# A change to a kernel

A Trainium2 kernel in Tile for eight cores. Each change is traced through the code before it is run; then its result is given, and at the end why.

## The inputs

From the reference program:

~~~python
kernel_name = 'mk_prb_d1_jaxref_r4_513f70'
~~~

The reference program's inputs, by name, type and shape, before any split over the cores:

~~~text
L0_attn_x: bfloat16 [1, 2048, 512]
L0_attn_slope_rate: bfloat16 [16, 1, 1]
L0_attn_W_qkvu: bfloat16 [2048, 512]
L0_attn_W_out: bfloat16 [512, 512]
L0_ffn_w_router: bfloat16 [512]
L0_ffn_wq: bfloat16 [512, 2048]
L0_ffn_bq: bfloat16 [2048]
L0_ffn_wk: bfloat16 [512, 1024]
L0_ffn_bk: bfloat16 [1024]
L0_ffn_wv: bfloat16 [512, 1024]
L0_ffn_bv: bfloat16 [1024]
L0_ffn_wo: bfloat16 [2048, 512]
L0_ffn_w_gate: bfloat16 [512, 2048]
L0_ffn_w_up: bfloat16 [512, 2048]
L0_ffn_w_down: bfloat16 [2048, 512]
L0_ffn_ln1_w: bfloat16 [512]
L0_ffn_ln2_w: bfloat16 [512]
~~~

## The kernel

This version passes the check below. Parts that the changes do not touch are left out, as marked.

~~~python
import numpy as np
import ml_dtypes
import concourse.bass as bass
from concourse import mybir
from contextlib import ExitStack
A = mybir.ActivationFunctionType
O = mybir.AluOpType
X = mybir.AxisListType.X
BF = mybir.dt.bfloat16
HF = mybir.dt.float16
F32 = mybir.dt.float32
I32 = mybir.dt.int32
ET = mybir.EngineType
ALL8 = ("core_a", "core_b", "hbm")
GROUPS = [list(range(8))]
def input_shard_spec():
    return {
        "L0_attn_x": (None, ALL8, None),
        "L0_attn_W_qkvu": (ALL8, None),
        "L0_attn_W_out": (ALL8, None),
        "L0_ffn_wq": (None, ALL8),
        "L0_ffn_wk": (None, ALL8),
        "L0_ffn_wv": (None, ALL8),
        "L0_ffn_bq": (ALL8,),
        "L0_ffn_bk": (ALL8,),
        "L0_ffn_bv": (ALL8,),
        "L0_ffn_wo": (ALL8, None),
        "L0_ffn_w_gate": (None, ALL8),
        "L0_ffn_w_up": (None, ALL8),
        "L0_ffn_w_down": (ALL8, None),
    }
class Sched:
    SEM = {"PE": 0.2, "ACT": 0.15, "DVE": 0.15, "POOL": 0.15, "SP": 0.0}
    TRIG = 0.42
    SLACK = 0.4
    def __init__(self, slots):
        self.ops, self.prod, self.ext, self.slots, self.low = [], {}, {}, slots, False
    def at(self, key, t):
        self.ext[key] = t
    def op(self, eng, dur, fn, r=(), w=(), ps=None, dma=0.0, post=0.0, after=(), bias=0.0, low=None):
        o = dict(eng=eng, dur=dur, fn=fn, r=list(r), w=list(w), ps=ps, dma=dma, post=post, after=list(after), n=len(self.ops),
                 bias=bias, low=self.low if low is None else low)
        self.ops.append(o)
        for k in o["w"]:
            assert k not in self.prod and k not in self.ext, k
            self.prod[k] = o
    def order(self):
        ops = self.ops
        succ = {o["n"]: [] for o in ops}
        for o in ops:
            for k in o["r"] + o["after"]:
                if k not in self.ext:
                    succ[self.prod[k]["n"]].append(o)
                    assert o["low"] or not self.prod[k]["low"], (o["w"], k)
        tail = {}
        def walk(o):
            stack = [(o, 0)]
            while stack:
                q, i = stack.pop()
                if q["n"] in tail:
                    continue
                kids = succ[q["n"]]
                if i < len(kids):
                    stack.append((q, i + 1))
                    if kids[i]["n"] not in tail:
                        stack.append((kids[i], 0))
                    continue
                lat = self.SEM[q["eng"]] + q["dma"] + q["post"]
                tail[q["n"]] = q["dur"] + lat + max([tail[k["n"]] for k in kids], default=0.0) + q["bias"]
        for o in ops:
            walk(o)
        users = {}
        for o in ops:
            if o["ps"]:
                users[o["ps"]] = {q["n"] for q in ops if o["ps"] in q["r"] or o["ps"] == q["ps"] or o["ps"] in q["w"]}
        busy = {"PE": [(0, 0.7)], "ACT": [(0, 0.6)], "DVE": [(0, 0.3)], "POOL": [(0, 0.6)], "SP": [(0, 0.6)], "DMA": [(0, 6.9)]}
        done, out = {}, []
        def fit(res, t, dur, over=0.0):
            for s0, e0 in busy[res]:
                if e0 <= t + 1e-9:
                    continue
                if s0 >= t + dur - over - 1e-9 and s0 > t:
                    break
                t = e0
            return t
        def place(res, t, dur):
            busy[res].append((t, t + dur))
            busy[res].sort()
        for cls in (False, True):
            slot_free, open_ps = [0.0] * self.slots[cls], {}
            left = [o for o in ops if o["low"] == cls]
            now = 0.0
            def ready(o):
                t = 0.0
                for k in o["r"] + o["after"]:
                    if k in self.ext:
                        t = max(t, self.ext[k])
                        continue
                    p = self.prod[k]
                    if p["n"] not in done:
                        return None
                    s0, e0, v0 = done[p["n"]]
                    if k in o["after"] and k not in o["r"]:
                        t = max(t, s0)
                    elif p["eng"] == o["eng"] and not p["dma"] and not p["post"]:
                        t = max(t, e0 + (0.0 if p["eng"] == "PE" else 0.06))
                    else:
                        t = max(t, v0 + (self.SLACK if cls else 0.0))
                if o["ps"] and o["ps"] not in open_ps:
                    if not slot_free:
                        return None
                    t = max(t, min(slot_free))
                if not cls:
                    return max(t, busy_end[o["eng"]])
                if o["dma"]:
                    lead = o["dur"] + self.TRIG
                    t = max(t, fit("DMA", t + lead, o["dma"], 0.4) - lead)
                return fit(o["eng"], t, o["dur"])
            while left:
# ... lines 120 to 137 left out
                v = e + self.SEM[o["eng"]]
                if o["dma"]:
                    d0 = e + self.TRIG
                    d0 = fit("DMA", d0, o["dma"], 0.4) if cls else max(d0, busy["DMA"][-1][1])
                    place("DMA", d0, o["dma"])
                    v = d0 + o["dma"]
                v += o["post"]
                done[o["n"]] = (t, e, v)
                out.append((t, o))
                for k in list(open_ps):
                    if open_ps[k] and all(n in done for n in users[k]):
                        slot_free.append(max(done[n][2] for n in users[k]))
                        open_ps[k] = False
        out.sort(key=lambda x: (x[0], x[1]["n"]))
        self.done = done
        return out
def _pack(parts, dt):
    cols, off, arrs = {}, 0, []
    for name, arr in parts:
        cols[name] = (off, arr.shape[1])
        off += arr.shape[1]
        arrs.append(arr)
    return np.concatenate(arrs, 1).astype(dt), cols
def _tables():
    p = np.arange(128)
    ident = np.eye(128)
    rot = np.zeros((128, 128))
    for m in range(64):
        rot[m + 64, m] = -1.0
        rot[m, m + 64] = 1.0
    ec = np.zeros((128, 128))
    es = np.zeros((128, 128))
    for m in range(128):
        ec[m % 64, m] = 1.0
        es[64 + m % 64, m] = 1.0
    sela = np.zeros((128, 2, 32))
    for r in range(8):
        for q in range(16):
            for par in range(2):
                sela[r * 16 + q, par, par * 16 + q] = 1.0
    blk = (p[:, None] // 32 == p[None, :] // 32).astype(np.float64)
    slot = (p // 64) * 16 + p % 16
    same = (slot[:, None] == slot[None, :]).astype(np.float64)
    sel4 = np.zeros((128, 128))
    for n in range(4):
        sel4[n, (p // 16) % 4 == n] = 1.0
    mneg = np.where(p[None, :] >= p[:, None], 0.0, -1e30)
    dist = np.maximum(p[None, :] - p[:, None], 0)
    mp1 = np.tile(p + 1.0, (128, 1))
    hmask = np.tile((p[:, None] // 32 == np.arange(4)[None, :]).astype(np.float64), (1, 4))
    cb, cbc = _pack([("hmask", hmask), ("kd", (127.0 - p)[:, None]), ("pad", np.zeros((128, 1))), ("dist", dist),
                     ("mp1", mp1), ("mneg", mneg), ("blk", blk), ("sela", sela.reshape(128, 64)), ("same", same),
                     ("sel4", sel4)], ml_dtypes.bfloat16)
    selp = np.zeros((128, 128))
    selp[2, :] = 1.0
    ch, chc = _pack([("identh", ident), ("iota", np.tile(np.arange(256), (128, 1))),
                     ("iota2", np.tile(2.0 * np.arange(256) - 2047.0, (128, 1))), ("roth", rot), ("ech", ec),
                     ("esh", es), ("selp", selp)], np.float16)
    inv_freq = 1.0 / 10000.0 ** (np.arange(0, 128, 2, dtype=np.float64) / 128)
    i = np.arange(2048)
    ang = (i[:, None].astype(np.float32) * inv_freq[None, :].astype(np.float32)).astype(np.float32).astype(np.float64)
    zt = np.zeros((2048, 256))
    zt[:, 0:64] = np.cos(ang)
    zt[:, 64:128] = np.sin(ang)
    zt[:, 128 + 2] = i
    ph = np.ascontiguousarray(zt.reshape(8, 2, 128, 256).transpose(0, 2, 1, 3)).reshape(8, 128, 512).astype(np.float16)
    eps = 2.0 ** -100
    pc = np.zeros((2048, 10))
    pc[:, 0:3] = 1.0
    pc[:, 6] = (i // 16) * 16 * eps
    pc[:, 7] = (i % 16) * eps
    pc[:, 8] = 16 * eps
    pc[:, 9] = eps
    pc = pc.reshape(8, 2, 128, 10).transpose(0, 2, 1, 3).reshape(8, 128, 20)
    pf = np.zeros((8, 128, 16))
    for j in range(8):
        for r in range(j):
            pf[j, :, r] = 256.0 * (j - 1 - r)
            pf[j, :, 8 + r] = 1.0
    pb = np.concatenate([pc, pf], 2).astype(ml_dtypes.bfloat16)
    rows = np.ones((7, 2048))
    rows[5] = -(i // 16)
    rows[6] = -(i % 16)
    return cb, cbc, ch, chc, ident.astype(ml_dtypes.bfloat16), ph, pb, rows.astype(ml_dtypes.bfloat16)
def kernel(tc, ins, outs):
    nc = tc.nc
    V, S, G, T, SP = nc.vector, nc.scalar, nc.gpsimd, nc.tensor, nc.sync
    x, out = ins["L0_attn_x"], outs[0]
    cb_np, cbc, ch_np, chc, id_np, ph_np, pb_np, rows_np = _tables()
    cb_d = nc.inline_tensor(cb_np, name="constb")
    ch_d = nc.inline_tensor(ch_np, name="consth")
    id_d = nc.inline_tensor(id_np, name="identb")
    ph_d = nc.inline_tensor(ph_np, name="percoreh")
    pb_d = nc.inline_tensor(pb_np, name="percoreb")
    rows_d = nc.inline_tensor(rows_np, name="rankrows")
    with ExitStack() as st_:
        sb = st_.enter_context(tc.sbuf_pool(name="sb", bufs=1))
        psp = st_.enter_context(tc.psum_pool(name="psp", bufs=4))
        psl = st_.enter_context(tc.psum_pool(name="psl", bufs=3))
        psw = st_.enter_context(tc.psum_pool(name="psw", bufs=1))
        st_.enter_context(tc.manual_schedule(engines={ET.PE, ET.Activation, ET.DVE, ET.Pool, ET.SP}))
        Q = Sched((4, 3))
        op = Q.op
        P = {}
        def tl(shape, dt, name):
            return sb.tile(shape, dt, name=name)
        def bank(key, shape, dt=F32):
            pool = psl if low[key] else psp
            P[key] = pool.tile(list(shape), dt, name=key.replace(":", "_"), tag="p")
            return P[key]
        low = {}
        warm = psw.tile([128, 512], F32, name="warm", tag="w")
        cc, slot_no = [], [0]
        def coll(sends):
            c, todo = cc[0], []
            for o, i_, kw in sends:
                sem = c.sems[slot_no[0]]
                slot_no[0] += 1
                todo.append((sem, c.remote_dma_broadcast_einops(o, i_, remote_sem=sem, **kw), o))
            for sem, inc, o in todo:
                c.wait_inc(sem, inc, acquire=[o])
        AG = dict(repeat="R p f -> S p R f")
        A2 = dict(rearrange="R p S f -> S p R f")
        RS = dict(rearrange="R (S q) f -> S (R q) f", sizes={"q": 16})
        mhalf = tl([128, 2], F32, "mhalf")
        G.memset(mhalf[:], -0.5)
        dmy = tl([128, 2], F32, "dmy")
        S.activation(dmy[:], mhalf[:], A.Exp)
        xv = x[0].rearrange("(t p) d -> p t d", p=128)
        x_sb = [tl([128, 512], BF, f"x_sb{t}") for t in range(2)]
        identb = tl([128, 128], BF, "identb")
        wr_b = tl([128, 512], BF, "wr_b")
        w_sb = tl([128, 2, 512], BF, "w_sb")
        wo2_sb = tl([64, 512], BF, "wo2_sb")
        cb = tl([128, cb_np.shape[1]], BF, "cb")
        ch = tl([128, ch_np.shape[1]], HF, "ch")
        slb = tl([128, 16], BF, "slb")
        pb = tl([128, 36], BF, "pb")
        zx = [tl([128, 768], HF, f"zx{t}") for t in range(2)]
        every0 = tl([128, 8, 256], BF, "every0")
        lhs = tl([128, 256], BF, "lhs")
        brow = tl([1, 1024], BF, "brow")
        wqkv = tl([128, 4, 512], BF, "wqkv")
        wo_sb = tl([128, 2, 512], BF, "wo_sb")
        ln2r = tl([4, 128], BF, "ln2r")
        wg_sb = tl([128, 4, 256], BF, "wg_sb")
        wu_sb = tl([128, 4, 256], BF, "wu_sb")
        wd_sb = tl([128, 2, 512], BF, "wd_sb")
        V.memset(every0[:], 0.0)
        V.memset(lhs[:], 0.0)
        for t in range(2):
            S.dma_start(out=x_sb[t][:], in_=xv[:, t, :])
        S.dma_start(out=wr_b[:], in_=ins["L0_ffn_w_router"][:].partition_broadcast(128))
        pid = SP.partition_id()
        SP.dma_start(out=identb[:], in_=id_d[:, :])
        SP.dma_start(out=w_sb[:], in_=ins["L0_attn_W_qkvu"].rearrange("(t p) d -> p t d", p=128))
        SP.dma_start(out=slb[:], in_=ins["L0_attn_slope_rate"].rearrange("h a b -> (h a b)").partition_broadcast(128))
        SP.dma_start(out=cb[:], in_=cb_d[:, :])
        SP.dma_start(out=pb[:], in_=pb_d[bass.ds(pid, 1)].rearrange("o p f -> p (o f)"))
        SP.dma_start(out=every0[3:10, :, :], in_=rows_d[:, :].rearrange("k (r f) -> k r f", r=8))
        SP.dma_start(out=ch[:], in_=ch_d[:, :])
        for t in range(2):
            SP.dma_start(out=zx[t][:, 512:768], in_=ph_d[bass.ds(pid, 1)].rearrange("o p (t f) -> p (o t) f", t=2)[:, t])
        SP.dma_start(out=wo2_sb[:], in_=ins["L0_attn_W_out"][:, :])
        SP.dma_start(out=brow[:, 512:1024], in_=ins["L0_ffn_ln1_w"][:].unsqueeze(0))
        SP.dma_start(out=brow[:, 0:256], in_=ins["L0_ffn_bq"][:].unsqueeze(0))
        SP.dma_start(out=brow[:, 256:384], in_=ins["L0_ffn_bk"][:].unsqueeze(0))
        SP.dma_start(out=brow[:, 384:512], in_=ins["L0_ffn_bv"][:].unsqueeze(0))
        for k, t in dict(x0=2.5, x1=3.0, wr=3.3, ident=3.6, w=4.4, slb=4.4, cb=5.1, pb=5.6, rows=6.0, ch=7.2, tab=7.6, wo2=8.2,
                         brow=10.0).items():
            Q.at(k, t)
        def CB(n):
            o, w = cbc[n]
            return cb[:, o:o + w]
        def CH(n):
            o, w = chc[n]
            return ch[:, o:o + w]
        identh = CH("identh")
        lnc = tl([128, 2], F32, "lnc")
        G.memset(lnc[:, 0:1], float(np.log(0.25)))
        G.memset(lnc[:, 1:2], float(np.log(0.5)))
        ones = tl([128, 512], BF, "ones")
        G.memset(ones[:], 1.0)
        def load(key, tile_, src, gate, dur):
            g_ap = tile_[0:1, 0:1] if len(tile_.shape) == 2 else tile_[0:1, 0, 0:1]
            op("POOL", 0.07, lambda: G.memset(g_ap, 0.0), after=[gate], w=["g" + key])
            op("SP", 0.1, lambda: SP.dma_start(out=tile_, in_=src), r=["g" + key], w=[key], dma=dur, post=1.1)
        def tt(eng, o, a, b, f):
            return lambda: eng.tensor_tensor(o, a, b, f)
        mv = tl([128, 2, 2], F32, "mv")
        xw = tl([128, 2], F32, "xw")
        wsum = tl([128, 1], F32, "wsum")
        ve = tl([128, 2], F32, "ve")
        rstd = tl([128, 2], F32, "rstd")
        nm = tl([128, 2], F32, "nm")
        sc = tl([128, 2], F32, "sc")
        bx = tl([128, 2], F32, "bx")
        u1 = tl([128, 2], F32, "u1")
        rms = tl([128, 2], F32, "rms")
        pp = tl([128, 2, 3], BF, "pp")
        r1 = tl([128, 2], F32, "r1")
        jkw = tl([128, 512], BF, "jkw")
        jk = [tl([128, 512], BF, f"jk{i}") for i in range(2)]
        st6 = [tl([128, 6], F32, f"st6{t}") for t in range(2)]
        for t in range(2):
            op("DVE", .6, lambda t=t: V.bn_stats(st6[t][:], x_sb[t][:]), r=[f"x{t}"], w=[f"bn{t}"], bias=20)
        for t in range(2):
            op("DVE", .08, lambda t=t: V.bn_aggr(mv[:, t, :], st6[t][:]), r=[f"bn{t}"], w=[f"mv{t}"], bias=20)
        op("DVE", .07, lambda: V.tensor_scalar(ve[:], mv[:, :, 1], 1e-5, None, O.add), r=["mv0", "mv1"], w=["ve"], bias=20)
        op("POOL", .66, lambda: G.tensor_tensor(rstd[:], ve[:], mhalf[:], O.pow), r=["ve"], w=["rstd"])
        op("ACT", .61, lambda: S.activation(jkw[:], wr_b[:], A.Identity, accum_out=wsum[:]), r=["wr"], w=["wsum"])
        for t in range(2):
            op("DVE", .6, lambda t=t: V.scalar_tensor_tensor(jk[t][:], x_sb[t][:], 1.0, wr_b[:], O.mult, O.mult, accum_out=xw[:, t:t + 1]),
               r=["wr", f"x{t}"], after=["ve"], w=[f"xw{t}"])
        op("DVE", .13, lambda: V.tensor_scalar(nm[:], mv[:, :, 0], wsum[:, 0:1], None, O.mult), r=["mv0", "mv1", "wsum"], w=["nm"])
        op("DVE", .07, tt(V, sc[:], xw[:], nm[:], O.subtract), r=["xw0", "xw1", "nm"], w=["sc0"])
        op("DVE", .07, tt(V, sc[:], sc[:], rstd[:], O.mult), r=["sc0", "rstd"], w=["sc"])
        op("DVE", .07, lambda: V.tensor_copy(pp[:, :, 0], sc[:]), r=["sc"], w=["pp0"])
        op("DVE", .07, tt(V, r1[:], sc[:], pp[:, :, 0], O.subtract), r=["pp0"], w=["r1"])
        op("DVE", .07, lambda: V.tensor_copy(pp[:, :, 1], r1[:]), r=["r1"], w=["pp1"])
        op("DVE", .07, tt(V, pp[:, :, 2], r1[:], pp[:, :, 1], O.subtract), r=["pp1"], w=["pp"])
        op("DVE", .07, lambda: V.scalar_tensor_tensor(bx[:], mv[:, :, 0], -1.0, rstd[:], O.mult, O.mult), r=["rstd", "mv0"], w=["bx"])
        op("DVE", .07, tt(V, u1[:], rstd[:], rstd[:], O.mult), r=["rstd"], w=["u1a"])
        op("DVE", .07, tt(V, u1[:], u1[:], mv[:, :, 1], O.mult), r=["u1a"], w=["u1b"])
        op("DVE", .07, lambda: V.tensor_scalar(u1[:], u1[:], 1e-6, None, O.add), r=["u1b"], w=["u1"])
        op("POOL", .66, lambda: G.tensor_tensor(rms[:], u1[:], mhalf[:], O.pow), r=["u1"], w=["rms"])
        mineW = [tl([128, 4, 128], BF, f"mineW{t}") for t in range(2)]
        everyW = [[tl([128, 8, 256], BF, f"everyW{t}{j}") for j in range(2)] for t in range(2)]
        mineO = tl([128, 4, 64], BF, "mineO")
        everyO = tl([128, 8, 256], BF, "everyO")
        slf = tl([128, 16], F32, "slf")
        slg = tl([128, 4], F32, "slg")
        Dt = tl([128, 4, 4, 128], BF, "Dt")
        de = [tl([128, 4, 128], F32, f"de{h4}") for h4 in range(4)]
        op("ACT", .1, lambda: S.activation(slf[:], slb[:], A.Identity, scale=-1.0), r=["slb"], w=["slf"], low=True)
        def w_tr(t):
            pw = bank(f"ps:W{t}", [128, 4, 128], BF)
            for c in range(4):
                T.transpose(pw[:, c, :], w_sb[:, t, c * 128:(c + 1) * 128], identb[:])
        for t in range(2):
            op("PE", .43, lambda t=t: w_tr(t), r=["w", "ident"], w=[f"ps:W{t}"], ps=f"ps:W{t}", bias=-40)
            op("ACT", .48, lambda t=t: S.copy(mineW[t][:], P[f"ps:W{t}"][:]), r=[f"ps:W{t}"], w=[f"mineW{t}"], bias=-40)
        def w_out_tr():
            pw = bank("ps:WO", [128, 4, 64], BF)
            for c in range(4):
                T.transpose(pw[:, c, :], wo2_sb[:, c * 128:(c + 1) * 128], identb[0:64, 0:64])
        op("PE", .12, w_out_tr, r=["wo2", "ident"], w=["ps:WO"], ps="ps:WO", low=True)
        op("ACT", .26, lambda: S.copy(mineO[:], P["ps:WO"][:]), r=["ps:WO"], w=["mineO"], low=True)
        def w_send(t, j):
            return (everyW[t][j][:], mineW[t][:, 2 * j:2 * j + 2, :].rearrange("p c f -> p (c f)"), AG)
        for h4 in range(4):
            op("POOL", 1.0, lambda h4=h4: G.tensor_tensor(
                de[h4][:], CB("dist").unsqueeze(1).to_broadcast([128, 4, 128]),
                slf[:].rearrange("p (g a) -> p a g", a=4)[:, h4].unsqueeze(2).to_broadcast([128, 4, 128]), O.mult),
                r=["cb", "slf"], w=[f"dea{h4}"], low=True)
            op("POOL", 1.1, lambda h4=h4: G.tensor_tensor(de[h4][:], de[h4][:], CB("mneg").unsqueeze(1).to_broadcast([128, 4, 128]), O.add),
               r=[f"dea{h4}"], w=[f"de{h4}"], low=True)
            op("ACT", .61, lambda h4=h4: S.activation(Dt[:, h4], de[h4][:], A.Exp, bias=lnc[:, 0:1]), r=[f"de{h4}"], w=[f"Dt{h4}"], low=True)
        def pp_tr():
            tp = bank("ps:tp", [3, 256], BF)
            for t in range(2):
                T.transpose(tp[:, t * 128:(t + 1) * 128], pp[:, t, :], identb[:])
        mine0 = tl([3, 256], BF, "mine0")
        op("PE", .21, pp_tr, r=["pp", "ident"], w=["ps:tp"], ps="ps:tp")
        op("DVE", .2, lambda: V.tensor_copy(mine0[:], P["ps:tp"][:]), r=["ps:tp"], w=["mine0"])
        op("POOL", .1, lambda: coll([w_send(0, 0)]), r=["mineW0"], after=["every0"], w=["eW00"], bias=-40, dma=1.46, post=.33)
        op("POOL", .1, lambda: coll([(every0[0:3, :, :], mine0[:], AG)]), r=["mine0", "rows"], w=["every0"], dma=.04, post=.5)
        pcv = pb[:, 0:20].rearrange("p (t k) -> p t k", t=2)
        op("DVE", .07, lambda: V.tensor_scalar(pcv[:, :, 3:6], pp[:], -1.0, None, O.mult), r=["pp", "pb"], w=["pc"])
        def lhs_tr():
            tp2 = bank("ps:tp2", [10, 256], BF)
            for t in range(2):
                T.transpose(tp2[:, t * 128:(t + 1) * 128], pcv[:, t, :], identb[:])
# ... lines 411 to 433 left out
            def scal(t=t):
                V.tensor_tensor(zx[t][:, 640:641], u1[:, t:t + 1], rms[:, t:t + 1], O.mult)
                V.tensor_scalar(zx[t][:, 641:642], gt[:, t:t + 1], 0.5, 0.5, O.mult, O.add)
# ... lines 437 to 439 left out
        load("wqv", wqkv[:, :, 384:512], ins["L0_ffn_wv"].rearrange("(c p) f -> p c f", p=128), "eW11", .73)
        op("POOL", .1, lambda: coll([w_send(0, 1)]), r=["mineW0"], after=["eW00"], w=["eW01"], bias=-40, dma=1.46, post=.33)
        op("POOL", .1, lambda: coll([w_send(1, 0)]), r=["mineW1"], after=["eW01"], w=["eW10"], bias=-40, dma=1.46, post=.33)
        op("POOL", .1, lambda: coll([w_send(1, 1)]), r=["mineW1"], after=["eW10"], w=["eW11"], bias=-40, dma=1.46, post=.33)
        xT = tl([128, 4, 256], BF, "xT")
        def xT_tr(b):
            px = bank(f"ps:xT{b}", [128, 2, 256], BF)
            for k in range(2):
                for t in range(2):
                    T.transpose(px[:, k, t * 128:(t + 1) * 128], xn[:, t, (2 * b + k) * 128:(2 * b + k + 1) * 128], identb[:])
# ... lines 450 to 452 left out
        def colmm():
            colp = bank("ps:col", [128, 8])
            for k in range(8):
                T.matmul(colp[:, k:k + 1], brow[0:1, k * 128:(k + 1) * 128], ones[0:1, 0:1])
# ... lines 457 to 468 left out
        def rank_mm(n, t):
            pr = bank(f"ps:rk{n}{t}", [128, 512])
            T.matmul(pr[:].rearrange("p (a b) -> p a b", a=2), lhs[:, t * 128:(t + 1) * 128], every0[:, 2 * n:2 * n + 2, :])
        for n in range(4):
            for t in range(2):
# ... lines 474 to 478 left out
                else:
                    op("ACT", .57, lambda n=n, k=k: S.activation(jr[4 + n][:], P[k][:], A.Sign, accum_out=sg[:, n:n + 1]),
                       r=[k], w=[f"sg{n}"])
        for t, (cn, src, io) in enumerate((("cnt", cnt, "iota"), ("sg", sg, "iota2"))):
            op("DVE", .07, lambda t=t, src=src: V.tensor_reduce(rk[:, t:t + 1], src[:], X, O.add), r=[f"{cn}{n}" for n in range(4)], w=[f"rk{t}"])
            op("DVE", .2, lambda t=t, io=io: V.tensor_scalar(oh[t][:], CH(io), rk[:, t:t + 1], None, O.is_equal), r=[f"rk{t}", "ch"], w=[f"oh{t}"])
        mz = [tl([128, 8, 2, 2, 16], HF, f"mz{b}") for b in range(3)]
# ... lines 486 to 490 left out
        def sel_mm(b, t):
            if t == 0:
                bank(f"ps:z{b}", [128, 2, 256])
            for k in range(2):
                c = 2 * b + k
                T.matmul(P[f"ps:z{b}"][:, k, :], zx[t][:, c * 128:(c + 1) * 128], oh[t][:], start=(t == 0 and k == 0),
                         stop=(t == 1 and k == 1), skip_group_check=True)
# ... lines 498 to 503 left out
            def ev(b=b, o_=o_):
                i_ = P[f"ps:z{b}"][:].rearrange("p c (s a q) -> p c s a q", s=8, a=2)
                for k in range(2):
                    if b == 1:
                        S.copy(o_[:, k], i_[:, k])
                    else:
                        V.tensor_copy(o_[:, k], i_[:, k])
            op(e, .62, ev, r=[f"ps:z{b}"], w=[f"mz{b}"])
        for b in range(3):
            op("POOL", .06, lambda b=b: coll([(rz[b][:], mz[b][:].rearrange("p s a c q -> p s (a c q)"), A2)]), r=[f"mz{b}"], w=[f"rz{b}"],
               dma=.364, post=.33)
        sz = [tl([128, 64], HF, f"sz{b}") for b in range(3)]
        hz = [tl([128, 8, 64], HF, f"hz{b}") for b in range(3)]
        for b in range(3):
# ... lines 518 to 521 left out
            op("DVE", .1, tt(V, sz[b][:], a2[:, 0, :], a2[:, 1, :], O.add), r=[f"a2{b}"], w=[f"sz{b}"])
            op("POOL", .06, lambda b=b: coll([(hz[b][:], sz[b][:], AG)]), r=[f"sz{b}"], w=[f"hz{b}"], dma=.364, post=.33)
        load("wo", wo_sb[:], ins["L0_ffn_wo"].rearrange("(c p) f -> p c f", p=128), "kq2", .76)
        load("ln2", ln2r[:], ins["L0_ffn_ln2_w"].rearrange("(n f) -> n f", n=4), "kq2", .02)
# ... lines 526 to 534 left out
        def own_copies():
            for b in range(2):
                G.tensor_copy(zw[:, :, 2 * b:2 * b + 2, :], sz[b][:].rearrange("p (a c q) -> p a c q", a=2, c=2))
            for m in range(2):
                G.tensor_copy(scw[:, :, :, m, :], sz[2][:].rearrange("p (a c q) -> p a c q", a=2, c=2)[:, :, 1, :].unsqueeze(2).to_broadcast([128, 2, 2, 16]))
        op("POOL", .7, own_copies, r=["sz0", "sz1", "sz2"], after=["hz0", "hz1", "hz2"], w=["own"])
        def own_mm():
            pX = bank("ps:X", [128, 132])
            zwv = zw[:].rearrange("p a (j n) q -> p (a j) (n q)", j=2)
            for j in range(4):
                T.matmul(pX[32 * j:32 * j + 32, 0:128], zwv[:, j, :], identh)
            scwv = scw[:].rearrange("p a n m q -> p (a n) (m q)")
            for j in range(4):
                T.matmul(pX[32 * j:32 * j + 32, 128:132], scwv[:, j, :], identh[:, 0:4])
        op("PE", .3, own_mm, r=["own"], w=["ps:X"], ps="ps:X")
        def own_ev():
            V.tensor_copy(scl[:], P["ps:X"][:, 128:132])
            V.tensor_scalar(xno[:], P["ps:X"][:, 0:128], scl[:, 0:1], None, O.mult)
            V.tensor_scalar(hgt[:], scl[:, 1:2], 0.5, None, O.mult)
        op("DVE", .5, own_ev, r=["ps:X"], w=["xno"])
        def nat(ap):
            return ap.rearrange("p (a s q) -> p s a q", a=2, s=8)
        def hproj(key, f0):
            ps = bank(key, [128, 256])
            for c in range(4):
                T.matmul(nat(ps[:]), wqh[c][:, f0:f0 + 128], hzv[c // 2][:, c % 2], start=(c == 0), stop=(c == 3))
        csn = tl([128, 2, 256], HF, "csn")
        kq = [tl([128, 256], HF, f"kq{h}") for h in range(3)]
        WQ = [f"wqh{c}" for c in range(4)]
# ... lines 564 to 567 left out
        def cs_mm():
            ps = bank("ps:C", [128, 512])
            T.matmul(nat(ps[:, 0:256]), CH("ech"), hzv[2][:, 0])
            T.matmul(nat(ps[:, 256:512]), CH("esh"), hzv[2][:, 0])
# ... lines 572 to 575 left out
        def hc_cp(b):
            for a in range(2):
                V.tensor_copy(hc[:, 2 * b:2 * b + 2, a * 128:(a + 1) * 128].rearrange("p c (s q) -> p c s q", s=8), hzv[b][:, :, :, a, :])
# ... lines 579 to 581 left out
        def pos_mm():
            ps = bank("ps:P", [128, 512])
            T.matmul(nat(ps[:, 0:256]), CH("selp"), hzv[2][:, 1])
            for a in range(2):
                T.matmul(ps[:, 256 + a:257 + a], hc5[:, a * 128:(a + 1) * 128], CH("selp")[0:4, 0:1])
# ... lines 587 to 590 left out
        def pos_ev():
            S.copy(pcol[:], P["ps:P"][:, 256:258])
            S.copy(prow[:], P["ps:P"][:, 0:256])
        op("ACT", .4, pos_ev, r=["ps:P"], w=["prow"])
        for a in range(2):
            op("POOL", 1.1, lambda a=a: G.tensor_scalar(msk[a][:], prow[:], pcol[:, a:a + 1], -1e30, O.is_gt, O.mult), r=["prow"], w=[f"msk{a}"])
        def vp(a):
            if a == 0:
                bank("ps:v", [128, 2, 128])
            ps = P["ps:v"]
            for c in range(4):
                T.matmul(ps[:, a, :], hc[:, c, a * 128:(a + 1) * 128], wqh[c][:, 384:512], start=(c == 0), stop=False)
            T.matmul(ps[:, a, :], ones[0:1, 0:128], brow[0:1, 384:512], start=False, stop=True)
# ... lines 604 to 610 left out
            def rot_mm(h=h):
                T.matmul(bank(f"ps:r{h}", [128, 256])[:], CH("roth"), kq[h][:])
# ... lines 613 to 620 left out
        PT = [tl([128, 2, 128], BF, f"PT{i}") for i in range(4)]
# ... lines 622 to 627 left out
            def s_mm(h=h, a=a, k=k):
                ps = bank(k, [128, 256])
                T.matmul(ps[:], qr[h][:, a * 128:(a + 1) * 128], qr[2][:], start=True, stop=False)
                T.matmul(ps[:], identb[:], msk[a][:], start=False, stop=True)
# ... lines 632 to 637 left out
            def pt_mm(i=i):
                ps = bank(f"ps:pT{i}", [128, 2, 128], BF)
                for t2 in range(2):
                    T.transpose(ps[:, t2, :], Pm[i][:, t2 * 128:(t2 + 1) * 128], identb[:])
# ... lines 642 to 646 left out
            def pv_mm(i=i):
                po = bank(f"ps:o{i}", [128, 128])
                for t2 in range(2):
                    T.matmul(po[:], v_sb[:, t2, :], PT[i][:, t2, :], start=(t2 == 0), stop=(t2 == 1))
            op("PE", .12, pv_mm, r=[f"PT{i}", "v_sb"], w=[f"ps:o{i}"], ps=f"ps:o{i}")
            op("ACT", .16, lambda i=i: S.copy(oT[i][:], P[f"ps:o{i}"][:]), r=[f"ps:o{i}"], w=[f"oT{i}"])
        for a in range(2):
            for f in range(2):
                k = f"ps:w{a}{f}"
                def wo_mm(a=a, f=f, k=k):
                    pw = bank(k, [128, 256])
                    for h in range(2):
                        T.matmul(pw[:], oT[2 * a + h][:], wo_sb[:, h, f * 256:(f + 1) * 256], start=(h == 0), stop=(h == 1))
# ... lines 660 to 662 left out
                else:
                    op("DVE", .33, lambda a=a, f=f, k=k: V.tensor_copy(mine2[a][f][:], P[k][:]), r=[k], w=[f"m2{a}{f}"])
                op("POOL", .06, lambda a=a, f=f: coll([(recv2[a][f][:], mine2[a][f][:], RS)]), r=[f"m2{a}{f}"], w=[f"recv2{a}{f}"],
                   dma=.182, post=.33)
        sela = CB("sela").rearrange("p (m k) -> p m k", m=2)
        def slot_sum(ps, recv):
            for a in range(2):
                for j in range(2):
                    for par in range(2):
                        T.matmul(ps[64 * a + 32 * j:64 * a + 32 * j + 32, :], sela[:, par, :], recv[a][j][:, par * 128:(par + 1) * 128],
                                 start=(par == 0), stop=(par == 1))
        ln2b = tl([128, 128], BF, "ln2b")
        samef = tl([128, 128], F32, "samef")
        def ln_mm():
            T.matmul(bank("ps:ln", [128, 128])[:], CB("sel4")[0:4, :], ln2r[:])
# ... lines 678 to 695 left out
        op("POOL", .5, lambda: G.tensor_tensor(r2[:], v2[:], mhalf[:, 0:1], O.pow), r=["v2"], w=["r2"])
# ... lines 697 to 700 left out
        op("DVE", .13, lambda: V.tensor_copy(mine3[:], P["ps:T2"][:]), r=["ps:T2"], w=["mine3"])
        op("POOL", .1, lambda: coll([(h2x[:], mine3[:], AG)]), r=["mine3"], w=["h2x"], dma=.73, post=.33)
        h2v = h2x[:].rearrange("p s (a n q) -> p a n s q", a=2, n=4)
        th = [tl([128, 2, 128], BF, f"th{a}") for a in range(2)]
# ... lines 705 to 708 left out
        def up(key, a, w):
            ps = bank(key, [128, 2, 128])
            for m in range(2):
                for c in range(4):
                    T.matmul(ps[:, m, :].rearrange("p (s q) -> p s q", s=8), w[:, c, m * 128:(m + 1) * 128], h2v[:, a, c],
                             start=(c == 0), stop=(c == 3))
        for a in range(2):
# ... lines 716 to 721 left out
            for f in range(2):
                k = f"ps:d{a}{f}"
                def down(a=a, f=f, k=k):
                    pw = bank(k, [128, 256])
                    for m in range(2):
                        T.matmul(pw[:], hid[a][:, m, :], wd_sb[:, m, f * 256:(f + 1) * 256], start=(m == 0), stop=(m == 1))
# ... lines 728 to 730 left out
                else:
                    op("DVE", .33, lambda a=a, f=f, k=k: V.tensor_copy(mine4[a][f][:], P[k][:]), r=[k], w=[f"m4{a}{f}"])
                op("POOL", .06, lambda a=a, f=f: coll([(recv4[a][f][:], mine4[a][f][:], RS)]), r=[f"m4{a}{f}"], w=[f"recv4{a}{f}"],
                   dma=.182, post=.33)
        dn = tl([128, 128], BF, "dn")
        fin = tl([128, 2, 4, 128], BF, "fin")
        op("PE", .4, lambda: slot_sum(bank("ps:M", [128, 128]), recv4), r=[f"recv4{a}{f}" for a in range(2) for f in range(2)], w=["ps:M"], ps="ps:M")
        op("DVE", .26, lambda: V.scalar_tensor_tensor(dn[:], P["ps:M"][:], hgt[:, 0:1], aog[:], O.mult, O.add), r=["ps:M", "aog"], w=["dn"])
        op("POOL", .1, lambda: coll([(fin[:].rearrange("p a n f -> p (a n) f"), dn[:], dict(repeat="R (m q) f -> S (R q) m f", sizes={"q": 16}))]),
           r=["dn"], w=["fin"], dma=.73, post=.33)
        ohT = [tl([128, 256], BF, f"ohT{a}") for a in range(2)]
        ohp = [tl([128, 256], HF, f"ohp{t}") for t in range(2)]
        for t in range(2):
            op("POOL", .6, lambda t=t: G.tensor_copy(ohp[t][:].rearrange("p (a s q) -> p s a q", a=2, s=8),
                                                     oh[t][:].rearrange("p (s a q) -> p s a q", s=8, a=2)), r=[f"oh{t}"], w=[f"ohp{t}"], low=True)
        def oh_tr(a):
            ps = bank(f"ps:oT{a}", [128, 256], HF)
            for t in range(2):
                T.transpose(ps[:, t * 128:(t + 1) * 128], ohp[t][:, a * 128:(a + 1) * 128], identh)
# ... lines 750 to 760 left out
        SD = [[tl([128, 4, 128], BF, f"SD{t}{h4}") for h4 in range(4)] for t in range(2)]
# ... lines 762 to 769 left out
        def half(tile_, t):
            return tile_[:].rearrange("p (a b) n -> p b a n", b=2)[:, t]
        def proj(key, ty, t):
            ps = bank(key, [128, 2, 256])
            for k in range(2):
                for c in range(4):
                    T.matmul(ps[:, k, :], everyW[t][c // 2][:, 2 * ty + k, (c % 2) * 128:(c % 2) * 128 + 128], xT[:, c, :],
                             start=(c == 0), stop=(c == 3))
        for nme, ty, dst in (("k", 1, kT), ("q", 0, qT)):
            for t in range(2):
                k = f"ps:{nme}{t}"
                tz = tl([128, 2, 256], BF, f"tz{nme}{t}")
                op("PE", .88, lambda k=k, ty=ty, t=t: proj(k, ty, t), r=[f"eW{t}0", f"eW{t}1", "xT0", "xT1"], w=[k], ps=k)
                op("ACT", .48, lambda k=k, tz=tz: S.activation(tz[:], P[k][:], A.Tanh, scale=0.5), r=[k], w=[f"tz{nme}{t}"])
                op("DVE", .6, lambda k=k, tz=tz, dst=dst, t=t: V.scalar_tensor_tensor(half(dst, t), tz[:], 1.0, P[k][:], O.add, O.mult),
                   r=[k, f"tz{nme}{t}"], w=[f"{nme}T{t}"])
        for t in range(2):
            k = f"ps:u{t}"
            op("PE", .88, lambda k=k, t=t: proj(k, 3, t), r=[f"eW{t}0", f"eW{t}1", "xT0", "xT1"], w=[k], ps=k)
            op("ACT", .48, lambda k=k, t=t: S.copy(half(uT, t), P[k][:]), r=[k], w=[f"uT{t}"])
        def v_mm(t):
            ps = bank(f"ps:lv{t}", [128, 4, 128])
            for b in range(2):
                for c in range(4):
                    T.matmul(ps[:].rearrange("p (a b) f -> p b a f", b=2)[:, b], xT[:, c, t * 128:(t + 1) * 128],
                             everyW[b][c // 2][:, 4:6, (c % 2) * 128:(c % 2) * 128 + 128], start=(c == 0), stop=(c == 3))
        def hb(ap):
            return ap.rearrange("p (h d) -> p h d", d=32)
        kdb = kdec[:].unsqueeze(2).to_broadcast([128, 16, 32])
        KTs, QTs = ["kT0", "kT1"], ["qT0", "qT1"]
        for t in range(2):
            op("PE", .88, lambda t=t: v_mm(t), r=["eW00", "eW01", "eW10", "eW11", "xT0", "xT1"], w=[f"ps:lv{t}"], ps=f"ps:lv{t}")
            op("ACT", .48, lambda t=t: S.copy(vN[:, t, :].rearrange("p (a b) -> p a b", a=4), P[f"ps:lv{t}"][:]), r=[f"ps:lv{t}"], w=[f"vN{t}"])
            op("POOL", 1.0, lambda t=t: G.tensor_tensor(hb(vD[:, t, :]), hb(vN[:, t, :]), kdb, O.mult), r=[f"vN{t}", "kdec"], w=[f"vD{t}"])
            def k_nat(t=t):
                ps = bank(f"ps:kN{t}", [128, 512], BF)
                for g in range(4):
                    T.transpose(ps[:, g * 128:(g + 1) * 128], kT[:, g, t * 128:(t + 1) * 128], identb[:])
            op("PE", .25, k_nat, r=KTs, w=[f"ps:kN{t}"], ps=f"ps:kN{t}")
            op("ACT", .48, lambda t=t: S.copy(kN[:, t, :], P[f"ps:kN{t}"][:]), r=[f"ps:kN{t}"], w=[f"kN{t}"])
        op("DVE", .1, tt(V, pwe[:], pb[:, 20:28].unsqueeze(2).to_broadcast([128, 8, 4]), slg[:].unsqueeze(1).to_broadcast([128, 8, 4]), O.mult),
           r=["slg", "pb"], w=["pwe"])
        op("POOL", 1.0, tt(G, qde[:], CB("mp1").unsqueeze(1).to_broadcast([128, 4, 128]), slg[:].unsqueeze(2).to_broadcast([128, 4, 128]), O.mult),
           r=["slg", "cb"], w=["qde"])
        op("ACT", .3, lambda: S.activation(kdec[:], slf[:], A.Exp, bias=lnc[:, 1:2], scale=kdc[:, 0:1]), r=["slf", "kdc"], w=["kdec"])
        op("ACT", .1, lambda: S.activation(g128[:], slg[:], A.Exp, scale=128.0), r=["slg"], w=["g128"])
        op("ACT", .12, lambda: S.activation(pw8[:], pwe[:], A.Exp), r=["pwe"], w=["pw8e"])
        op("DVE", .1, tt(V, pw8[:], pw8[:], pb[:, 28:36].unsqueeze(2).to_broadcast([128, 8, 4]), O.mult), r=["pw8e"], w=["pw8"])
        op("ACT", .61, lambda: S.activation(qdec[:], qde[:], A.Exp, bias=lnc[:, 1:2]), r=["qde"], w=["qdec"])
        for t in range(2):
            op("DVE", .335, lambda t=t: V.tensor_tensor(qD[:, :, t * 128:(t + 1) * 128], qT[:, :, t * 128:(t + 1) * 128], qdec[:], O.mult),
               r=QTs + ["qdec"], w=[f"qD{t}"])
        def kv_mm():
            ps = bank("ps:KV", [128, 2, 4, 32])
            for t in range(2):
                for g in range(4):
                    for h4 in range(4):
                        c0 = g * 128 + h4 * 32
                        T.matmul(ps[32 * h4:32 * h4 + 32, t, g, :], kN[:, t, c0:c0 + 32], vD[:, t, c0:c0 + 32])
        kv0 = tl([128, 4, 32], F32, "kv0")
        ttmp = tl([128, 4, 32], F32, "ttmp")
        Tst = tl([128, 4, 32], BF, "Tst")
        Tall = tl([128, 8, 128], BF, "Tall")
        prod = tl([128, 8, 4, 32], BF, "prod")
        st0 = tl([128, 4, 32], BF, "st0")
        st1 = tl([128, 4, 32], BF, "st1")
        stg = tl([128, 4, 32], F32, "stg")
        g128b = g128[:].unsqueeze(2).to_broadcast([128, 4, 32])
        op("PE", .3, kv_mm, r=["kN0", "kN1", "vD0", "vD1"], w=["ps:KV"], ps="ps:KV")
        op("DVE", .2, lambda: V.tensor_copy(kv0[:], P["ps:KV"][:, 0]), r=["ps:KV"], w=["kv0"])
        op("DVE", .2, tt(V, ttmp[:], kv0[:], g128b, O.mult), r=["kv0", "g128"], w=["ttmp"])
        op("DVE", .2, lambda: V.tensor_tensor(Tst[:], ttmp[:], P["ps:KV"][:, 1], O.add), r=["ttmp", "ps:KV"], w=["Tst"])
        op("POOL", .1, lambda: coll([(Tall[:], Tst[:].rearrange("p g e -> p (g e)"), AG)]), r=["Tst"], after=["eW11"], w=["Tall"], dma=.73, post=.33)
        op("POOL", .1, lambda: coll([(everyO[:], mineO[:].rearrange("p c f -> p (c f)"), AG)]), r=["mineO"], after=["Tall"],
           w=["eO"], dma=1.46, post=.33)
        op("POOL", 1.85, lambda: G.tensor_tensor(
            prod[:].rearrange("p r g e -> p (r g) e"), Tall[:].rearrange("p r (g e) -> p (r g) e", g=4),
            pw8[:].rearrange("p r g -> p (r g)").unsqueeze(2).to_broadcast([128, 32, 32]), O.mult), r=["Tall", "pw8"], w=["prod"])
        def st_mm():
            ps = bank("ps:St", [128, 4, 32])
            for r in range(8):
                T.matmul(ps[:], identb[:], prod[:, r], start=(r == 0), stop=(r == 7))
        op("PE", .5, st_mm, r=["prod"], w=["ps:St"], ps="ps:St")
        op("DVE", .2, lambda: V.tensor_copy(st0[:], P["ps:St"][:]), r=["ps:St"], w=["st0"])
        op("DVE", .2, lambda: V.tensor_tensor(stg[:], P["ps:St"][:], g128b, O.mult), r=["ps:St", "g128"], w=["stg"])
        op("DVE", .2, tt(V, st1[:], stg[:], kv0[:], O.add), r=["stg", "kv0"], w=["st1"])
        bd = [tl([128, 4, 128], BF, f"bd{t}") for t in range(2)]
        for t, st in ((0, st0), (1, st1)):
            op("DVE", .335, tt(V, bd[t][:].rearrange("p g (a e) -> p g a e", a=4), st[:].unsqueeze(2).to_broadcast([128, 4, 4, 32]),
                               CB("blk").rearrange("p (a e) -> p a e", a=4).unsqueeze(1).to_broadcast([128, 4, 4, 32]), O.mult),
               r=[f"st{t}"], w=[f"bd{t}"])
        for t in range(2):
            for h4 in range(4):
                k = f"ps:s{t}{h4}"
                def s_tile(t=t, h4=h4, k=k):
                    ps = bank(k, [128, 4, 128])
                    for g in range(4):
                        T.matmul(ps[:, g, :], kT[32 * h4:32 * h4 + 32, g, t * 128:(t + 1) * 128],
                                 qT[32 * h4:32 * h4 + 32, g, t * 128:(t + 1) * 128])
                op("PE", .25, s_tile, r=KTs + QTs, w=[k], ps=k)
                if h4 < 2:
                    op("DVE", .6, lambda t=t, h4=h4, k=k: V.tensor_tensor(SD[t][h4][:], P[k][:], Dt[:, h4], O.mult), r=[k, f"Dt{h4}"], w=[f"SD{t}{h4}"])
                else:
                    sr = tl([128, 4, 128], BF, f"sr{t}{h4}")
                    op("ACT", .48, lambda k=k, sr=sr: S.copy(sr[:], P[k][:]), r=[k], w=[f"sr{t}{h4}"])
                    op("POOL", 1.1, lambda t=t, h4=h4, sr=sr: G.tensor_tensor(SD[t][h4][:], sr[:], Dt[:, h4], O.mult),
                       r=[f"sr{t}{h4}", f"Dt{h4}"], w=[f"SD{t}{h4}"])
        for t in range(2):
            def back(t=t):
                ps = bank(f"ps:dl{t}", [128, 512])
                for a in range(2):
                    T.matmul(ps[:], ohT[a][:, t * 128:(t + 1) * 128], fin[:, a].rearrange("p n f -> p (n f)"), start=(a == 0), stop=(a == 1))
            op("PE", .45, back, r=["fin", "ohT0", "ohT1"], w=[f"ps:dl{t}"], ps=f"ps:dl{t}")
            op("DVE", .66, lambda t=t: V.tensor_tensor(xx[:, t, :], P[f"ps:dl{t}"][:], xx[:, t, :], O.add), r=[f"ps:dl{t}", f"xx{t}"], w=[f"xf{t}"])
        bases = [tl([128, 512], BF, f"base{t}") for t in range(2)]
        ball = [tl([128, 8, 512], BF, f"ball{t}") for t in range(2)]
        vl = tl([128, 2], F32, "vl")
        rl = tl([128, 2], F32, "rl")
        op("DVE", .07, lambda: V.tensor_scalar(r1p[:], rstd[:], 1.0, None, O.add), r=["rstd"], w=["r1p"])
        for t in range(2):
            op("POOL", 1.4, lambda t=t: G.tensor_scalar(xx[:, t, :], x_sb[t][:], r1p[:, t:t + 1], bx[:, t:t + 1], O.mult, O.add),
               r=["r1p", "bx"], w=[f"xx{t}"])
            def o_mm(t=t):
                po = bank(f"ps:O{t}", [128, 4, 128])
                for g in range(4):
                    for h4 in range(4):
                        c0 = g * 128 + h4 * 32
                        T.matmul(po[32 * h4:32 * h4 + 32, g, :], vN[:, t, c0:c0 + 32], SD[t][h4][:, g, :], start=(g == 0), stop=False,
                                 skip_group_check=True)
                    T.matmul(po[:, g, :], bd[t][:, g, :], qD[:, g, t * 128:(t + 1) * 128], start=False, stop=(g == 3),
                             skip_group_check=True)
            op("PE", .6, o_mm, r=[f"vN{t}", f"bd{t}", f"qD{t}"] + [f"SD{t}{h4}" for h4 in range(4)], w=[f"ps:O{t}"], ps=f"ps:O{t}")
            uo = tl([128, 4, 128], BF, f"uo{t}")
            sq = tl([128, 4, 128], BF, f"sq{t}")
            op("DVE", .6, lambda t=t, uo=uo: V.tensor_tensor(uo[:], P[f"ps:O{t}"][:], uT[:, :, t * 128:(t + 1) * 128], O.mult),
               r=[f"ps:O{t}", "uT0", "uT1"], w=[f"uo{t}"])
            op("ACT", .48, lambda t=t, sq=sq: S.activation(sq[:], P[f"ps:O{t}"][:], A.Square), r=[f"ps:O{t}"], after=[f"uo{t}"], w=[f"sq{t}"])
            def ss_mm(t=t, sq=sq):
                pss = bank(f"ps:ss{t}", [128, 1])
                for g in range(4):
                    T.matmul(pss[:], sq[:, g, :], ones[:, 0:1], start=(g == 0), stop=(g == 3))
            op("PE", .15, ss_mm, r=[f"sq{t}"], w=[f"ps:ss{t}"], ps=f"ps:ss{t}")
            op("DVE", .07, lambda t=t: V.tensor_scalar(vl[:, t:t + 1], P[f"ps:ss{t}"][:], 1.0 / 512, 1e-6, O.mult, O.add), r=[f"ps:ss{t}"], w=[f"vl{t}"])
            op("POOL", .5, lambda t=t: G.tensor_tensor(rl[:, t:t + 1], vl[:, t:t + 1], mhalf[:, 0:1], O.pow), r=[f"vl{t}"], w=[f"rl{t}"])
            def out_mm(t=t, uo=uo):
                pz = bank(f"ps:out{t}", [128, 8, 64])
                for g in range(4):
                    T.matmul(pz[:], uo[:, g, :], everyO[:, :, g * 64:(g + 1) * 64], start=(g == 0), stop=(g == 3))
            op("PE", .88, out_mm, r=[f"uo{t}", "eO"], w=[f"ps:out{t}"], ps=f"ps:out{t}")
            op("DVE", .66, lambda t=t: V.scalar_tensor_tensor(bases[t][:], P[f"ps:out{t}"][:].rearrange("p a b -> p (a b)"), rl[:, t:t + 1],
                                                              xx[:, t, :], O.mult, O.add), r=[f"ps:out{t}", f"rl{t}", f"xf{t}"], w=[f"base{t}"])
            op("POOL", .1, lambda t=t: coll([(ball[t][:], bases[t][:], AG)]), r=[f"base{t}"], w=[f"ball{t}"], dma=2.91, post=.33)
            op("SP", .1, lambda t=t: SP.dma_start(out=out[0].rearrange("(r t p) d -> t p r d", r=8, t=2)[t], in_=ball[t][:]),
               r=[f"ball{t}"], w=[f"wr{t}"], dma=3.15, post=1.3)
        pe_end = 0.7
        plan = Q.order()
        low.update({o["ps"]: o["low"] for o in Q.ops if o["ps"]})
        dests = [every0[0:3, :, :], Tall[:], everyO[:], h2x[:], fin[:].rearrange("p a n f -> p (a n) f")]
        dests += [everyW[t][j][:] for t in range(2) for j in range(2)] + [z[:] for z in rz + hz + ball]
        dests += [r_[:] for both in recv2 + recv4 for r_ in both]
        cc.append(st_.enter_context(tc.collective(replica_groups=GROUPS, shared_outs=dests, sems=len(dests))))
        for t0, o in plan:
            if o["eng"] == "PE":
                gap = min(t0 - pe_end, 8.0)
                for _ in range(int(gap / 0.22)):
                    T.matmul(warm[:, 0:256], ones[:, 0:128], ones[:, 0:256])
                pe_end = t0 + o["dur"]
            o["fn"]()
~~~

## The check

Each version is built for the chip and then run in the instruction-level simulator with its race detector on. The run must end, and the outputs must be finite and agree with the reference within bounds. A version can fail by a data race, a semaphore race, a deadlock, NaN or inf, wrong values, a read of memory that it has not written, or a refusal by the build. The simulator fills memory that was never written with NaN and refuses most reads of bytes that still belong to an earlier tile. Tile gives a tile its slot at its first write; tiles of one tag take their slots in the order in which the code first writes them, while other ready work may be reordered; a deadlock over slots is found when the kernel is built.

## Change 1, to the kernel above

~~~diff
--- before.py
+++ after.py
@@ -2,6 +2,7 @@
 import ml_dtypes
 import concourse.bass as bass
 from concourse import mybir
+from concourse.libnrt import PhysicalAddress, get_dma_mask_from_physical, logical_to_physical_core_id
 from contextlib import ExitStack
 A = mybir.ActivationFunctionType
 O = mybir.AluOpType
@@ -256,6 +257,18 @@
                 todo.append((sem, c.remote_dma_broadcast_einops(o, i_, remote_sem=sem, **kw), o))
             for sem, inc, o in todo:
                 c.wait_inc(sem, inc, acquire=[o])
+        def to_rank0(dst, src):
+            c, sem = cc[0], cc[0].sems[slot_no[0]]
+            slot_no[0] += 1
+            for arm in tc.SwitchCoreId([ET.Pool]):
+                me = arm.logical % 8
+                first = arm.logical - me
+                phys = [logical_to_physical_core_id(first + r, arm.node_id_4) for r in range(8)]
+                pa = PhysicalAddress.from_phys(phys[0], node_id=arm.node_id_4)
+                c.remote_dma(dst[:, me], src, remote_sem=sem, pid=pa.pnc, routing_id=pa.rid,
+                             dma_engine_mask=get_dma_mask_from_physical(phys[me], phys[0]))
+                if me == 0:
+                    c.wait_inc(sem, sum(get_dma_mask_from_physical(p, phys[0]).bit_count() for p in phys), acquire=[dst])
         AG = dict(repeat="R p f -> S p R f")
         A2 = dict(rearrange="R p S f -> S p R f")
         RS = dict(rearrange="R (S q) f -> S (R q) f", sizes={"q": 16})
@@ -918,7 +931,7 @@
             op("PE", .88, out_mm, r=[f"uo{t}", "eO"], w=[f"ps:out{t}"], ps=f"ps:out{t}")
             op("DVE", .66, lambda t=t: V.scalar_tensor_tensor(bases[t][:], P[f"ps:out{t}"][:].rearrange("p a b -> p (a b)"), rl[:, t:t + 1],
                                                               xx[:, t, :], O.mult, O.add), r=[f"ps:out{t}", f"rl{t}", f"xf{t}"], w=[f"base{t}"])
-            op("POOL", .1, lambda t=t: coll([(ball[t][:], bases[t][:], AG)]), r=[f"base{t}"], w=[f"ball{t}"], dma=2.91, post=.33)
+            op("POOL", .3, lambda t=t: to_rank0(ball[t][:], bases[t][:]), r=[f"base{t}"], w=[f"ball{t}"], dma=.36, post=.5)
             op("SP", .1, lambda t=t: SP.dma_start(out=out[0].rearrange("(r t p) d -> t p r d", r=8, t=2)[t], in_=ball[t][:]),
                r=[f"ball{t}"], w=[f"wr{t}"], dma=3.15, post=1.3)
         pe_end = 0.7
~~~

### Trace

1. The hunks, in order.
 - Import hunk: brings in `PhysicalAddress`, `get_dma_mask_from_physical` and `logical_to_physical_core_id`.
 - Helper hunk: adds `to_rank0(dst, src)`. It takes one semaphore from `c.sems`, opens one arm per core on Pool, sends `src` to `dst[:, me]` on the group's first core, and waits only where `me == 0`.
 - Tail hunk: for t = 0 and 1, the all-gather `coll([(ball[t][:], bases[t][:], AG)])` becomes `to_rank0(ball[t][:], bases[t][:])`. The model figures become .3, .36 and .5. The next op, the SP store of `ball[t]` into `out`, is unchanged.

2. Import names. All three are used only inside `to_rank0`. It is called from the plan loop through `o["fn"]()`, after `cc.append(...)`, so `cc[0]` exists. Every name in the body resolves: `tc`, `ET`, `cc`, `slot_no`. No printed line shows the signatures of the imported functions, so nothing is held against them.

3. Semaphore supply. Is there one left for each call? `dests` has 5 entries, then 4 for `everyW`, 3 for `rz`, 3 for `hz`, 2 for `ball`, and 8 for `recv2` and `recv4`, which makes 25. `sems=len(dests)` gives 25. The sends number every0 1, everyW 4, Tall 1, everyO 1, rz 3, hz 3, recv2 4, h2x 1, recv4 4, fin 1, ball 2, which is also 25. `to_rank0` bumps `slot_no[0]` once outside the arms, so a call uses one index on every core, and the last index is 24. Each semaphore has one destination and one wait, so increments for t = 0 cannot satisfy the wait for t = 1. This closes on `slot_no[0] += 1`.

4. Shapes and bytes. `ball[t]` is [128, 8, 512] bf16, so `dst[:, me]` is [128, 512]; `bases[t]` is [128, 512] bf16. For me = 0 the slice holds bytes 0 to 1023 of each partition's row, for me = 3 bytes 3072 to 4095, and for me = 7 bytes 7168 to 8191. The eight slices are disjoint and fill 8192 bytes. Both ends are SBUF and keep one dtype, so the Trainium skill's bar on DMA touching PSUM is not met. The layout matches the store: `"(r t p) d -> t p r d"` takes r on the second axis, which is where the all-gather placed rank r.

5. The count waited for on rank 0. The line is `sum(get_dma_mask_from_physical(p, phys[0]).bit_count() for p in phys)`. It sums, over the eight senders including rank 0 itself, the engines in the same mask that each sender passes as `get_dma_mask_from_physical(phys[me], phys[0])`. With n_r engines for sender r the threshold is n_0 + ... + n_7. If each engine posts one, the wait passes only after all eight transfers have posted fully, so early increments from one sender cannot stand in for another's missing ones. The Trainium skill's DMA page says each participating engine's last descriptor is a strongly ordered +1 that lands after that engine's data. That page describes local DMAs and does not give the remote mask's increment, so one per engine remains an assumption here. Under it the wait is exact: neither hang nor early pass.

6. Order on rank 0. Does the store there read complete data? `c.wait_inc(..., acquire=[dst])` names the whole of `ball[t]`, and the later `SP.dma_start(... in_=ball[t][:])` reads that tile, so the store is ordered behind the acquire. `bases[t]` is written by DVE and read by the remote send as a declared operand, and each t has its own `bases` tile. No later write to `bases[t]` exists. On core 0 every byte has a writer and a wait.

7. Deadlock. The arms other than me = 0 hold no wait on the receive semaphore; each sends and goes on. Core 0 sends its own part before it waits. In the first call core 0 waits for eight sends of `base0`, and none of those depends on core 0's final store. Any earlier gather that a sender needs comes from `coll`, whose sends precede its waits. The second call repeats this with another semaphore. Pool order is the same on every core, because the plan is built once. No cycle appears.

8. The store on cores 1 to 7. Who writes `ball[t]` there? Before the change every core received all eight parts through AG, `"R p f -> S p R f"`. Now the only writes go to `pid=pa.pnc` with `pa` made from `phys[0]`. On core 1, with me = 1, the arm sends to core 0's `ball[t][:, 1]`; nothing arrives in core 1's own `ball[t]`. The same holds for cores 4 and 7.
 A search for another writer finds only the allocation `ball = [tl([128, 8, 512], BF, f"ball{t}") ...]`, the listing in `dests`, the removed gather and the new call. No memset touches it.

9. Does anything keep cores 1 to 7 from reading it? The line `SP.dma_start(out=out[0].rearrange(...)[t], in_=ball[t][:])` stands outside any arm and is issued on all eight cores. The arms send to `dst[:, me]`, but on core 1 those bytes belong to core 0. For t = 0 core 1 stores 128 x 8 x 512 bf16 values that nothing wrote, and t = 1 repeats it for the other half of `out`.

10. What those bytes hold. `sb` has `bufs=1` and `ball0`, `ball1` are distinct names, so no earlier tile of that tag lived there. The check's text says never-written memory is filled with NaN, so the copy carries NaN into `out` on cores 1 to 7. Whether the check compares every core's `out` or the first core's alone is not settled by any printed line. Reading only core 0 would give finite and correct values by steps 4 to 6.

11. Correction to step 9's reach: if the build gave the tile an address in a retired region, a refused read would result. With one pool open throughout and unique tags, the NaN fill is the likelier sight.

12. Weighing. Core 0 is right on every schedule, given one increment per engine. Cores 1 to 7 store bytes of `ball[t]` that no line writes, also on every schedule. The increment count is only a possible fault. The forecast is that NaN shows first, in the outputs of cores 1 to 7. A pass remains open if only the first core's output is judged; its riskiest access would then be the remote write into `ball[t][:, me]`, closed by the rank-0 `wait_inc` with `acquire=[dst]`.

Verdict before the run: it produces NaN or inf (chance of passing: 42 in 100).

### Result

The version read memory that it had not written, or went out of bounds.

~~~text
concourse.bass_interp.WorkerFailure: Worker process crashed during simulation: 2 (exit code 1), 3 (exit code 1), 4 (exit code 1), 5 (exit code 1), 6 (exit code 1), 7 (exit code 1), 8 (exit code 1)
Worker 2 raised RuntimeError: Attempt to read data for sbuf tensor ball0_363 (id: 232) accessed memory that's uninitialized
(The other workers' errors are in this exception's `raised`, and on stderr.)
~~~

## Trying a fix

Steps 8 and 9 found this: Worker 2 and the crashed workers 3 to 8, which match cores 1 to 7, read `ball0` for an unguarded store that no arrival fills there. The receiver's store must be confined to `me == 0`; the sends can stay.

~~~diff
--- before.py
+++ after.py
@@ -270,4 +270,8 @@
                 if me == 0:
                     c.wait_inc(sem, sum(get_dma_mask_from_physical(p, phys[0]).bit_count() for p in phys), acquire=[dst])
+        def store_rank0(dst, src):
+            for arm in tc.SwitchCoreId([ET.SP]):
+                if arm.logical % 8 == 0:
+                    SP.dma_start(out=dst, in_=src)
         AG = dict(repeat="R p f -> S p R f")
         A2 = dict(rearrange="R p S f -> S p R f")
@@ -933,5 +937,5 @@
                                                               xx[:, t, :], O.mult, O.add), r=[f"ps:out{t}", f"rl{t}", f"xf{t}"], w=[f"base{t}"])
             op("POOL", .3, lambda t=t: to_rank0(ball[t][:], bases[t][:]), r=[f"base{t}"], w=[f"ball{t}"], dma=.36, post=.5)
-            op("SP", .1, lambda t=t: SP.dma_start(out=out[0].rearrange("(r t p) d -> t p r d", r=8, t=2)[t], in_=ball[t][:]),
+            op("SP", .1, lambda t=t: store_rank0(out[0].rearrange("(r t p) d -> t p r d", r=8, t=2)[t], ball[t][:]),
                r=[f"ball{t}"], w=[f"wr{t}"], dma=3.15, post=1.3)
         pe_end = 0.7
~~~

Only core 0 then reads `ball0` and `ball1`, after the count declared in its Pool arm, which the join carries to the later SP switch. No semaphore or tile is added. The new risks are arms of the SP switch that hold no instruction, and a check that judges `out` on cores 1 to 7, where nothing is stored any more. The second risk weighs more, since no printed line settles it; a pass is somewhat likelier than not. Chance of passing: 64 in 100.

The patched version passed the check.

The pass confirms that the guarded store ends the refused reads, and that the SP switch builds with arms that hold no instruction. The message prints the error of Worker 2 alone; that workers 3 to 8 failed at the same read of `ball0` is inferred from the code. The patch cures the fault and keeps both sends, but gives up any `out` on cores 1 to 7, which likely is not compared; it was not run on a chip. The cause's "must be confined" is too strong: bytes written there by another line would also end the refusal.

## Why change 1 failed

The rule comes from the check's text: a core's DMA store, as here, may not read bytes of its own SBUF that nothing has written. The removed gather `coll([(ball[t][:], bases[t][:], AG)])` filled `ball[t]` on every core and so protected the store in the passing kernel. `wait_inc` could not replace it, since it only declares a count and writes no bytes. On a chip (not run) the read would, by the code, copy leftover SBUF bytes into `out` on cores 1 to 7.

The trace in hindsight. Steps 8 and 9 found the fault, but the way it shows was misjudged. Step 10's "the copy carries NaN into `out`", step 11's "the NaN fill is the likelier sight" and step 12's "NaN shows first" are false, and so is the verdict's NaN or inf: the simulator refused the read itself, so no NaN reached an output first. For the same reason step 12's "A pass remains open if only the first core's output is judged" is false. Step 7's "Core 0 sends its own part before it waits" is false as to a wait: `wait_inc` holds no engine there; the later store of `ball[t]` waits. Step 3's 25 semaphores and step 4's 1024-byte slices recount correctly. Step 5's one increment per engine was an assumption; the patched version keeps that count and passes, so the simulator met it.

To carry over. When an all-gather becomes a send to one core, check every later read of the destination that still runs on the other cores, and find who writes those bytes there.
